# First version of the fused DLRM tower in raw Bass: embedding gathers, per-sample Gram interactions, and a three-layer top MLP with hand-written semaphores

A Trainium2 kernel in raw Bass, reviewed for correctness before it was run.

## The reference

~~~python
import numpy as np
import jax
import jax.numpy as jnp
def _softmax(x, axis=-1):
    return jax.nn.softmax(x, axis=axis)
def _gelu(x):
    return jax.nn.gelu(x, approximate=True)
def _silu(x):
    return jax.nn.silu(x)
def _sigmoid(x):
    return jax.nn.sigmoid(x)
def _layernorm(x, axis=-1, eps=1e-05):
    m = jnp.mean(x, axis=axis, keepdims=True)
    v = jnp.var(x, axis=axis, keepdims=True)
    return (x - m) / jnp.sqrt(v + eps)
def _scatter_add(tgt, idx, src, axis=0):
    return tgt.at[idx].add(src)
def _segment_sum(src, seg, n):
    return jax.ops.segment_sum(src, seg, n)
kernel_name = 'mk_dlrm_tower_d1_rec_r8_bcf234'
def setup_inputs(seed: int=0):
    np.random.seed(seed)
    _w = jnp.asarray
    def _rec_inputs():
        import jax
        import jax.numpy as jnp
        _tk = jax.random.key(seed)
        ids = jnp.stack([jax.random.randint(jax.random.fold_in(_tk, 200 + f), (512,), 0, v, jnp.int32) for f, v in enumerate([125000, 12500, 12500, 1250, 1250, 1250, 1250, 1250, 1000, 1000, 12500, 1250, 12500, 1000, 12500, 1000, 1000, 1000, 12500, 1000, 12500, 1000, 12500, 1250, 1000, 1250])], axis=1)
        tbl_0 = 0.05 * jax.random.normal(jax.random.fold_in(_tk, 500 + 0), (125000, 128), jnp.float32)
        tbl_1 = 0.05 * jax.random.normal(jax.random.fold_in(_tk, 500 + 1), (12500, 128), jnp.float32)
        tbl_2 = 0.05 * jax.random.normal(jax.random.fold_in(_tk, 500 + 2), (12500, 128), jnp.float32)
        tbl_3 = 0.05 * jax.random.normal(jax.random.fold_in(_tk, 500 + 3), (1250, 128), jnp.float32)
        tbl_4 = 0.05 * jax.random.normal(jax.random.fold_in(_tk, 500 + 4), (1250, 128), jnp.float32)
        tbl_5 = 0.05 * jax.random.normal(jax.random.fold_in(_tk, 500 + 5), (1250, 128), jnp.float32)
        tbl_6 = 0.05 * jax.random.normal(jax.random.fold_in(_tk, 500 + 6), (1250, 128), jnp.float32)
        tbl_7 = 0.05 * jax.random.normal(jax.random.fold_in(_tk, 500 + 7), (1250, 128), jnp.float32)
        tbl_8 = 0.05 * jax.random.normal(jax.random.fold_in(_tk, 500 + 8), (1000, 128), jnp.float32)
        tbl_9 = 0.05 * jax.random.normal(jax.random.fold_in(_tk, 500 + 9), (1000, 128), jnp.float32)
        tbl_10 = 0.05 * jax.random.normal(jax.random.fold_in(_tk, 500 + 10), (12500, 128), jnp.float32)
        tbl_11 = 0.05 * jax.random.normal(jax.random.fold_in(_tk, 500 + 11), (1250, 128), jnp.float32)
        tbl_12 = 0.05 * jax.random.normal(jax.random.fold_in(_tk, 500 + 12), (12500, 128), jnp.float32)
        tbl_13 = 0.05 * jax.random.normal(jax.random.fold_in(_tk, 500 + 13), (1000, 128), jnp.float32)
        tbl_14 = 0.05 * jax.random.normal(jax.random.fold_in(_tk, 500 + 14), (12500, 128), jnp.float32)
        tbl_15 = 0.05 * jax.random.normal(jax.random.fold_in(_tk, 500 + 15), (1000, 128), jnp.float32)
        tbl_16 = 0.05 * jax.random.normal(jax.random.fold_in(_tk, 500 + 16), (1000, 128), jnp.float32)
        tbl_17 = 0.05 * jax.random.normal(jax.random.fold_in(_tk, 500 + 17), (1000, 128), jnp.float32)
        tbl_18 = 0.05 * jax.random.normal(jax.random.fold_in(_tk, 500 + 18), (12500, 128), jnp.float32)
        tbl_19 = 0.05 * jax.random.normal(jax.random.fold_in(_tk, 500 + 19), (1000, 128), jnp.float32)
        tbl_20 = 0.05 * jax.random.normal(jax.random.fold_in(_tk, 500 + 20), (12500, 128), jnp.float32)
        tbl_21 = 0.05 * jax.random.normal(jax.random.fold_in(_tk, 500 + 21), (1000, 128), jnp.float32)
        tbl_22 = 0.05 * jax.random.normal(jax.random.fold_in(_tk, 500 + 22), (12500, 128), jnp.float32)
        tbl_23 = 0.05 * jax.random.normal(jax.random.fold_in(_tk, 500 + 23), (1250, 128), jnp.float32)
        tbl_24 = 0.05 * jax.random.normal(jax.random.fold_in(_tk, 500 + 24), (1000, 128), jnp.float32)
        tbl_25 = 0.05 * jax.random.normal(jax.random.fold_in(_tk, 500 + 25), (1250, 128), jnp.float32)
        _rk = jax.random.fold_in(_tk, 7)
        r_dense_features = -0.000520686 + 1.00062 * jax.random.normal(jax.random.fold_in(_rk, 101), (512, 128), jnp.float32)
        W_top1 = 0.0405887 * jax.random.normal(jax.random.fold_in(_tk, 801), (607, 512), jnp.float32)
        W_top2 = 0.0441942 * jax.random.normal(jax.random.fold_in(_tk, 802), (512, 256), jnp.float32)
        W_top3 = 0.0625 * jax.random.normal(jax.random.fold_in(_tk, 803), (256, 1), jnp.float32)
        b_top1 = jnp.zeros((512,), jnp.float32)
        b_top2 = jnp.zeros((256,), jnp.float32)
        return (r_dense_features, ids, tbl_0, tbl_1, tbl_2, tbl_3, tbl_4, tbl_5, tbl_6, tbl_7, tbl_8, tbl_9, tbl_10, tbl_11, tbl_12, tbl_13, tbl_14, tbl_15, tbl_16, tbl_17, tbl_18, tbl_19, tbl_20, tbl_21, tbl_22, tbl_23, tbl_24, tbl_25, W_top1, b_top1, W_top2, b_top2, W_top3)
    r_dense_features, ids, tbl_0, tbl_1, tbl_2, tbl_3, tbl_4, tbl_5, tbl_6, tbl_7, tbl_8, tbl_9, tbl_10, tbl_11, tbl_12, tbl_13, tbl_14, tbl_15, tbl_16, tbl_17, tbl_18, tbl_19, tbl_20, tbl_21, tbl_22, tbl_23, tbl_24, tbl_25, W_top1, b_top1, W_top2, b_top2, W_top3 = _rec_inputs()
    def _L0_rec_setup():
        import jax, jax.numpy as jnp
        import numpy as np
        F = 26
        N = F + 1
        _TRIU_I, _TRIU_J = np.triu_indices(N, k=1)
        key = jax.random.key(seed)
        k1, k2 = jax.random.split(key)
        B, D = (2048, 128)
        dense_features = jax.random.normal(k1, (B, D), dtype=jnp.float32)
        sparse_features = jax.random.normal(k2, (B, F, D), dtype=jnp.float32)
        return {'dense_features': dense_features, 'sparse_features': sparse_features}
    _L0_rec_all = _L0_rec_setup()
    _L0_rec_in = {k: v for k, v in _L0_rec_all.items() if k in ()}
    del _L0_rec_all
    return {'r_dense_features': r_dense_features, 'ids': ids, 'tbl_0': tbl_0, 'tbl_1': tbl_1, 'tbl_2': tbl_2, 'tbl_3': tbl_3, 'tbl_4': tbl_4, 'tbl_5': tbl_5, 'tbl_6': tbl_6, 'tbl_7': tbl_7, 'tbl_8': tbl_8, 'tbl_9': tbl_9, 'tbl_10': tbl_10, 'tbl_11': tbl_11, 'tbl_12': tbl_12, 'tbl_13': tbl_13, 'tbl_14': tbl_14, 'tbl_15': tbl_15, 'tbl_16': tbl_16, 'tbl_17': tbl_17, 'tbl_18': tbl_18, 'tbl_19': tbl_19, 'tbl_20': tbl_20, 'tbl_21': tbl_21, 'tbl_22': tbl_22, 'tbl_23': tbl_23, 'tbl_24': tbl_24, 'tbl_25': tbl_25, 'W_top1': W_top1, 'b_top1': b_top1, 'W_top2': W_top2, 'b_top2': b_top2, 'W_top3': W_top3}
def reference(r_dense_features, ids, tbl_0, tbl_1, tbl_2, tbl_3, tbl_4, tbl_5, tbl_6, tbl_7, tbl_8, tbl_9, tbl_10, tbl_11, tbl_12, tbl_13, tbl_14, tbl_15, tbl_16, tbl_17, tbl_18, tbl_19, tbl_20, tbl_21, tbl_22, tbl_23, tbl_24, tbl_25, W_top1, b_top1, W_top2, b_top2, W_top3):
    import jax
    import jax.numpy as jnp
    def _L0_rec_ref(dense_features, sparse_features):
        import jax, jax.numpy as jnp
        import numpy as np
        F = 26
        N = F + 1
        _TRIU_I, _TRIU_J = np.triu_indices(N, k=1)
        combined = jnp.concatenate([dense_features[:, None, :], sparse_features], axis=1)
        interactions = jnp.einsum('bnd,bmd->bnm', combined, combined)
        interactions_flat = interactions[:, _TRIU_I, _TRIU_J]
        return jnp.concatenate([dense_features, interactions_flat], axis=1)
    e = jnp.stack([tbl_0[ids[:, 0]], tbl_1[ids[:, 1]], tbl_2[ids[:, 2]], tbl_3[ids[:, 3]], tbl_4[ids[:, 4]], tbl_5[ids[:, 5]], tbl_6[ids[:, 6]], tbl_7[ids[:, 7]], tbl_8[ids[:, 8]], tbl_9[ids[:, 9]], tbl_10[ids[:, 10]], tbl_11[ids[:, 11]], tbl_12[ids[:, 12]], tbl_13[ids[:, 13]], tbl_14[ids[:, 14]], tbl_15[ids[:, 15]], tbl_16[ids[:, 16]], tbl_17[ids[:, 17]], tbl_18[ids[:, 18]], tbl_19[ids[:, 19]], tbl_20[ids[:, 20]], tbl_21[ids[:, 21]], tbl_22[ids[:, 22]], tbl_23[ids[:, 23]], tbl_24[ids[:, 24]], tbl_25[ids[:, 25]]], axis=1)
    z = _L0_rec_ref(r_dense_features, e)
    z = z.reshape(z.shape[0], -1)
    h = jnp.concatenate([z, r_dense_features], axis=1)
    h = jnp.maximum(h @ W_top1 + b_top1, 0.0)
    h = jnp.maximum(h @ W_top2 + b_top2, 0.0)
    y = h @ W_top3
    return y
_drawn_inputs = setup_inputs
def setup_inputs(seed=0):
    import zlib
    import numpy as np
    out = dict(_drawn_inputs(seed))
    spreads = {'b_top1': (0.0, 0.1), 'b_top2': (0.0, 0.1)}
    factors = {}
    for name, (base, spread) in spreads.items():
        noise = np.random.default_rng([zlib.crc32(name.encode()), seed]).standard_normal(out[name].shape)
        drawn = base * np.exp(spread * noise) if base else spread * noise
        out[name] = jnp.asarray(drawn.astype(out[name].dtype))
    for name, factor in factors.items():
        out[name] = (out[name] * factor).astype(out[name].dtype)
    return out
~~~

## The kernel

A first version; none has passed the check yet.

The kernel gathers the 26 embedding rows of each sample with indirect DMAs, transposes them with the dense row into a feature-major buffer, and forms Gram blocks for four samples per matmul. VectorE and ScalarE copy the diagonal blocks into a packed pair layout, four slots of 32 partitions per chunk, so that the first layer becomes seven accumulating matmuls plus one for the dense part. The two dense slices of W_top1 are added once, and zero rows in the packed weights remove the unwanted pairs. Tiles of 128 samples are double-buffered, and explicit semaphores order all five engines.

~~~python
from contextlib import ExitStack
import concourse.bass as bass
from concourse import mybir
F32 = mybir.dt.float32
I32 = mybir.dt.int32
ALU = mybir.AluOpType
ACT = mybir.ActivationFunctionType
P = 128
Q = 32
NSPARSE = 26
NF = NSPARSE + 1
NSLOT = NF - 1
GS = 4
TF = 4
def dlrm_tower(nc, dense, ids, tables, w1, b1, w2, b2, w3, out):
    batch, _ = ids.shape
    nt = batch // P
    h1n = w1.shape[1]
    h2n = w2.shape[1]
    m1 = h1n // P
    m2 = h2n // P
    nc_pair = -(-NSLOT // 4)
    n_tg = -(-NF // TF)
    n_gram = P // GS
    gb = 8
    n_gb = n_gram // gb
    with ExitStack() as ctx:
        def sb(name, shape, dt=F32):
            return ctx.enter_context(nc.sbuf_tensor(name, shape, dt))
        def ps(name, shape):
            return ctx.enter_context(nc.psum_tensor(name, shape, F32))
        def sem(name):
            return ctx.enter_context(nc.semaphore(name))
        idx = sb("idx", [P, nt * NSPARSE], I32)
        ident = sb("ident", [P, P])
        dense_sb = sb("dense_sb", [P, nt, P])
        rows = sb("rows", [P, nt, NSPARSE, P])
        feat_T = sb("feat_T", [P, 2, P, Q])
        pairs = sb("pairs", [P, 2, nc_pair, P])
        w1_pair = sb("w1_pair", [P, nc_pair, h1n])
        w1_dense = sb("w1_dense", [P, 3, h1n])
        w2_sb = sb("w2_sb", [P, m1, h2n])
        vec_rows = sb("vec_rows", [m1 + 2 * m2, P])
        vec_T = sb("vec_T", [P, m1 + 2 * m2])
        b1_sb = vec_T[:, 0:m1]
        b2_sb = vec_T[:, m1:m1 + m2]
        w3_sb = vec_T[:, m1 + m2:m1 + 2 * m2]
        h1_T = sb("h1_T", [P, m1, P])
        h2_T = sb("h2_T", [P, m2, P])
        y_sb = sb("y_sb", [P, nt])
        ps_tp = ps("ps_tp", [P, 2, TF, P])
        ps_gram = ps("ps_gram", [P, 2, gb, GS, Q])
        ps_h1 = ps("ps_h1", [P, m1, P])
        ps_h2 = ps("ps_h2", [P, 512])
        idx_in = sem("idx_in")
        dense_in = sem("dense_in")
        w1_in = sem("w1_in")
        wd_in = sem("wd_in")
        w2_in = sem("w2_in")
        vec_in = sem("vec_in")
        vec_tp = sem("vec_tp")
        vec_ready = sem("vec_ready")
        ident_zero = sem("ident_zero")
        ident_ready = sem("ident_ready")
        w1_zero = sem("w1_zero")
        pad_zero = sem("pad_zero")
        wd_ready = sem("wd_ready")
        rows_in = [[sem(f"rows_in_{t}_{k}") for k in range(n_tg)] for t in range(nt)]
        tp_done = sem("tp_done")
        feat_dve = sem("feat_dve")
        feat_act = sem("feat_act")
        gram_done = sem("gram_done")
        pairs_dve = sem("pairs_dve")
        pairs_act = sem("pairs_act")
        h1_mm = sem("h1_mm")
        h1_ready = sem("h1_ready")
        h2_mm = sem("h2_mm")
        h2_ready = sem("h2_ready")
        y_mm = sem("y_mm")
        y_ready = sem("y_ready")
        out_done = sem("out_done")
        def group_features(k):
            return range(TF * k, min(TF * k + TF, NF))
        def feat_by_dve(s):
            return s // 2 + 1 if s >= 0 else 0
        def feat_by_act(s):
            return (s + 1) // 2
        block = ctx.enter_context(nc.Block())
        @block.sync
        def _(sp):
            sp.dma_start(idx[:, :], ids.rearrange("(p t) f -> p (t f)", t=nt)).then_inc(idx_in, 16)
            sp.dma_start(dense_sb[:, :, :], dense.rearrange("(p t) d -> p t d", t=nt)).then_inc(dense_in, 16)
            sp.dma_start(vec_rows[0:m1, :], b1.rearrange("(m p) -> m p", p=P)).then_inc(vec_in, 16)
            sp.dma_start(vec_rows[m1:m1 + m2, :], b2.rearrange("(m p) -> m p", p=P)).then_inc(vec_in, 16)
            sp.dma_start(vec_rows[m1 + m2:, :], w3.rearrange("(m p) n -> m (p n)", p=P)).then_inc(vec_in, 16)
            sp.wait_ge(w1_zero, 1)
            row = P
            for i in range(NSLOT):
                n = NF - 1 - i
                p0 = Q * (i % 4) + i + 1
                sp.dma_start(w1_pair[p0:p0 + n, i // 4, :], w1[row:row + n, :]).then_inc(w1_in, 16)
                row += n
            sp.dma_start(w1_dense[:, 0, :], w1[0:P, :]).then_inc(wd_in, 16)
            sp.dma_start(w1_dense[:, 1, :], w1[row:row + P, :]).then_inc(wd_in, 16)
            sp.dma_start(w2_sb[:, :, :], w2.rearrange("(m p) n -> p m n", p=P)).then_inc(w2_in, 16)
            sp.wait_ge(y_ready, nt)
            sp.dma_start(out.rearrange("(p t) o -> p (t o)", t=nt), y_sb[:, :]).then_inc(out_done, 16)
            sp.wait_ge(out_done, 16)
        @block.gpsimd
        def _(pool):
            nc.gpsimd.memset(ident[:, :], 0.0).then_inc(ident_zero, 1)
            pool.wait_ge(ident_zero, 1)
            nc.gpsimd.affine_select(out=ident[:, :], in_=ident[:, :], compare_op=ALU.not_equal, fill=1.0,
                                    base=0, pattern=[[-1, P]], channel_multiplier=1).then_inc(ident_ready, 1)
            pool.wait_ge(idx_in, 16)
            for t in range(nt):
                for f in range(NSPARSE):
                    c = t * NSPARSE + f
                    pool.indirect_dma_start(
                        rows[:, t, f, :], None, tables[f][:, :],
                        bass.IndirectOffsetOnAxis(ap=idx[:, c:c + 1], axis=0),
                    ).then_inc(rows_in[t][(f + 1) // TF], 16)
        @block.tensor
        def _(pe):
            pe.wait_ge(ident_ready, 1)
            pe.wait_ge(vec_in, 48)
            nc.tensor.transpose(ps_h2[:, 0:m1 + 2 * m2], vec_rows[:, :],
                                ident[0:m1 + 2 * m2, 0:m1 + 2 * m2]).then_inc(vec_tp, 1)
            for t in range(nt):
                for k in range(n_tg):
                    s = t * n_tg + k
                    if s == 0:
                        pe.wait_ge(dense_in, 16)
                    pe.wait_ge(rows_in[t][k], 16 * sum(n > 0 for n in group_features(k)))
                    if s >= 2:
                        if s % 2 == 0:
                            pe.wait_ge(feat_dve, feat_by_dve(s - 2))
                        else:
                            pe.wait_ge(feat_act, feat_by_act(s - 2))
                    for n in group_features(k):
                        src = dense_sb[:, t, :] if n == 0 else rows[:, t, n - 1, :]
                        last = nc.tensor.transpose(ps_tp[:, s % 2, n % TF, :], src, ident[:, :])
                    last.then_inc(tp_done, 1)
                pe.wait_ge(feat_dve, feat_by_dve(t * n_tg + n_tg - 1))
                pe.wait_ge(feat_act, feat_by_act(t * n_tg + n_tg - 1))
                if t == 0:
                    pe.wait_ge(pad_zero, 1)
                for a in range(n_gb):
                    u = t * n_gb + a
                    if u >= 2:
                        pe.wait_ge(pairs_dve, u - 1)
                        pe.wait_ge(pairs_act, u - 1)
                    for q in range(gb):
                        p0 = GS * (a * gb + q)
                        feats = feat_T[:, t % 2, p0:p0 + GS, :]
                        last = nc.tensor.matmul(ps_gram[:, u % 2, q, :, 0:NSLOT],
                                                feats.rearrange("d g n -> d (g n)"),
                                                feats[:, :, 0:NSLOT], start=True, stop=True)
                    last.then_inc(gram_done, 1)
                if t == 0:
                    pe.wait_ge(w1_in, 16 * NSLOT)
                    pe.wait_ge(wd_ready, 1)
                if t >= 1:
                    pe.wait_ge(h1_ready, m1 * t)
                for m in range(m1):
                    nc.tensor.matmul(ps_h1[:, m, :], w1_dense[:, 2, m * P:(m + 1) * P],
                                     feat_T[:, t % 2, :, 0], start=True, stop=False)
                    if m == 0:
                        pe.wait_ge(pairs_dve, n_gb * (t + 1))
                        pe.wait_ge(pairs_act, n_gb * (t + 1))
                    for c in range(nc_pair):
                        last = nc.tensor.matmul(ps_h1[:, m, :], w1_pair[:, c, m * P:(m + 1) * P],
                                                pairs[:, t % 2, c, :], start=False, stop=(c == nc_pair - 1))
                    last.then_inc(h1_mm, 1)
                if t == 0:
                    pe.wait_ge(w2_in, 16)
                    pe.wait_ge(vec_ready, 1)
                pe.wait_ge(h1_ready, m1 * (t + 1))
                if t >= 1:
                    pe.wait_ge(y_ready, t)
                for m in range(m2):
                    for c in range(m1):
                        last = nc.tensor.matmul(ps_h2[:, m * P:(m + 1) * P], w2_sb[:, c, m * P:(m + 1) * P],
                                                h1_T[:, c, :], start=(c == 0), stop=(c == m1 - 1))
                    last.then_inc(h2_mm, 1)
                pe.wait_ge(h2_ready, m2 * (t + 1))
                for c in range(m2):
                    last = nc.tensor.matmul(ps_h2[:, h2n:h2n + 1], h2_T[:, c, :], w3_sb[:, c:c + 1],
                                            start=(c == 0), stop=(c == m2 - 1))
                last.then_inc(y_mm, 1)
        def pick(copy, t, a, g, r):
            u = t * n_gb + a
            nch = len(range(r, NSLOT, 4))
            src = ps_gram[Q * g:Q * g + Q, u % 2, :, g, r:NSLOT:4].rearrange("j q c -> j c q")
            p0 = GS * a * gb + g
            dst = pairs[Q * r:Q * r + Q, t % 2, 0:nch, p0:p0 + GS * (gb - 1) + 1:GS]
            return copy(dst, src)
        @block.vector
        def _(dve):
            nc.vector.memset(w1_pair[:, :, :], 0.0).then_inc(w1_zero, 1)
            nc.vector.memset(feat_T[:, :, :, NF:Q], 0.0).then_inc(pad_zero, 1)
            dve.wait_ge(vec_tp, 1)
            nc.vector.tensor_copy(vec_T[:, :], ps_h2[:, 0:m1 + 2 * m2]).then_inc(vec_ready, 1)
            dve.wait_ge(wd_in, 32)
            nc.vector.tensor_tensor(w1_dense[:, 2, :], w1_dense[:, 0, :], w1_dense[:, 1, :],
                                    ALU.add).then_inc(wd_ready, 1)
            for t in range(nt):
                for k in range(n_tg):
                    s = t * n_tg + k
                    if s % 2 == 0:
                        dve.wait_ge(tp_done, s + 1)
                        if t >= 2:
                            dve.wait_ge(h1_mm, m1 * (t - 1))
                        cnt = len(group_features(k))
                        nc.vector.tensor_copy(
                            feat_T[:, t % 2, :, TF * k:TF * k + cnt].rearrange("d p n -> d n p"),
                            ps_tp[:, 0, 0:cnt, :]).then_inc(feat_dve, 1)
                if t >= 2:
                    dve.wait_ge(h1_mm, m1 * (t - 1))
                for a in range(n_gb):
                    dve.wait_ge(gram_done, t * n_gb + a + 1)
                    for g in range(GS // 2):
                        for r in range(4):
                            last = pick(nc.vector.tensor_copy, t, a, g, r)
                    last.then_inc(pairs_dve, 1)
                if t == 0:
                    dve.wait_ge(vec_ready, 1)
                for m in range(m2):
                    dve.wait_ge(h2_mm, m2 * t + m + 1)
                    if m == 0 and t >= 1:
                        dve.wait_ge(y_mm, t)
                    nc.vector.tensor_scalar(h2_T[:, m, :], ps_h2[:, m * P:(m + 1) * P], b2_sb[:, m:m + 1], 0.0,
                                            ALU.add, ALU.max).then_inc(h2_ready, 1)
                dve.wait_ge(y_mm, t + 1)
                nc.vector.tensor_copy(y_sb[:, t:t + 1], ps_h2[:, h2n:h2n + 1]).then_inc(y_ready, 1)
        @block.scalar
        def _(act):
            for t in range(nt):
                for k in range(n_tg):
                    s = t * n_tg + k
                    if s % 2 == 1:
                        act.wait_ge(tp_done, s + 1)
                        if t >= 2:
                            act.wait_ge(h1_mm, m1 * (t - 1))
                        cnt = len(group_features(k))
                        nc.scalar.copy(
                            feat_T[:, t % 2, :, TF * k:TF * k + cnt].rearrange("d p n -> d n p"),
                            ps_tp[:, 1, 0:cnt, :]).then_inc(feat_act, 1)
                if t >= 2:
                    act.wait_ge(h1_mm, m1 * (t - 1))
                for a in range(n_gb):
                    act.wait_ge(gram_done, t * n_gb + a + 1)
                    for g in range(GS // 2, GS):
                        for r in range(4):
                            last = pick(nc.scalar.copy, t, a, g, r)
                    last.then_inc(pairs_act, 1)
                if t == 0:
                    act.wait_ge(vec_ready, 1)
                for m in range(m1):
                    act.wait_ge(h1_mm, m1 * t + m + 1)
                    if m == 0 and t >= 1:
                        act.wait_ge(h2_mm, m2 * t)
                    nc.scalar.activation(h1_T[:, m, :], ps_h1[:, m, :], ACT.Relu,
                                         bias=b1_sb[:, m:m + 1]).then_inc(h1_ready, 1)
TABLES = [f"tbl_{f}" for f in range(NSPARSE)]
INPUTS = ["r_dense_features", "ids"] + TABLES + ["W_top1", "b_top1", "W_top2", "b_top2", "W_top3"]
def kernel(**inputs):
    import numpy as np
    import concourse.bacc as bacc
    from concourse.bass_utils import run_bass_kernel_spmd
    nc = bacc.Bacc("TRN2", target_bir_lowering=False, num_devices=1)
    arrays, ap = {}, {}
    for name in INPUTS:
        a = np.ascontiguousarray(inputs[name])
        arrays[f"in_{name}"] = a
        ap[name] = nc.dram_tensor(f"in_{name}", a.shape, mybir.dt.from_np(a.dtype), kind="ExternalInput").ap()
    out = nc.dram_tensor("out_y", (inputs["ids"].shape[0], 1), F32, kind="ExternalOutput").ap()
    dlrm_tower(nc, ap["r_dense_features"], ap["ids"], [ap[n] for n in TABLES],
               ap["W_top1"], ap["b_top1"], ap["W_top2"], ap["b_top2"], ap["W_top3"], out)
    r = run_bass_kernel_spmd(nc, [arrays], core_ids=[0])
    return r.results[0]["out_y"]
~~~

## The check

The check is the build for the chip, then a run in the instruction-level simulator with its race detector on. The run must end, and the outputs must be finite and agree with the reference within bounds. The ways it can end:

A. it passes
B. a data race: two accesses to the same memory (SBUF, PSUM or DRAM) that nothing orders, a PSUM bank conflict among them
C. a semaphore race: a wait that different increments can meet, or an increment or clear that is not ordered with a wait and can change what the wait sees
D. deadlock or hang: instructions wait on each other for ever, whether the build finds the cycle, the simulator stops, or the run times out
E. NaN or inf turns up in an output or on the way
F. wrong values: finite, but they differ from the reference by more than the check allows
G. a read of memory that was never written or still holds another tile's data, or an access out of bounds
H. the build refuses the kernel: no space, an operand or instruction that the hardware rules do not allow, or a check of the builder such as low-precision accumulation
I. the chip stops the program with an error

## The review, before the run

Sizes for batch 512: `nt`=4, `m1`=4, `m2`=2, `nc_pair`=7, `n_tg`=7, `n_gb`=4.

**Pair buffer contents (least trusted).** `pairs` is `[P, 2, 7, P]`, and only `pick` writes it. `pick` writes `pairs[Q * r:Q * r + Q, t % 2, 0:nch, ...]` with `nch = len(range(r, NSLOT, 4))`.
- For r=0 and r=1, slots 0..24 and 1..25 give nch=7.
- For r=2 and r=3, slots 2..22 and 3..23 give nch=6.
- So chunk 6 is never written on partitions 64–127, in either buffer.

The first layer reads `pairs[:, t % 2, c, :]` for every c in `range(nc_pair)`, on all 128 partitions. The only memsets are `ident`, `w1_pair` and the feature pad `feat_T[:, :, :, NF:Q]`; none covers `pairs`. `w1_pair` is zero on those rows, but zero times NaN is NaN. The c=6 matmul of t=0, m=0 sums over the partitions, so it spoils the whole of `ps_h1[:, 0, :]`. The simulator fills unwritten SBUF with NaN, so nothing hides this.

**PSUM banks.** The four tensors use 2+4+1+1 = 8 banks.
- `ps_tp` gives each slot its own bank, and each `ps_gram` buffer has two.
- DVE and ACT read the same Gram banks, but on g=0,1 and g=2,3, which are different quadrants.
- `ps_h1` is a single bank. ACT reads `ps_h1[:, m, :]` after `h1_mm >= m1*t+m+1` while PE already writes column block m+1, with nothing ordering the two.
- `ps_h2` has the same pattern between DVE and PE.

The Trainium skill's page "PSUM — Partial Sum Buffer" calls this a collision by bank and quadrant, even at disjoint columns. It is a second real fault. It can first occur only after the m=0 group, which already contains the NaN matmul.

**Accumulation bits.** Groups in `ps_h1` and `ps_h2` run one after another, so a later `start` clears the bits of a finished group only. Safe.

**Semaphore counts.**
- `rows_in` waits for 3, 4, 4, 4, 4, 4, 3 gathers, matching `(f + 1) // TF`.
- `vec_in` 48, `wd_in` 32 and `w1_in` 16·26 are full totals, so no partial wait is ambiguous.
- `feat_by_dve` and `feat_by_act` count even and odd steps correctly; t=0 gives 4 and 3.
- `pairs_dve >= u - 1` releases the Gram buffer of u−2.

**Buffer reuse.**
- `feat_T` and `pairs` are rewritten at t≥2 after `h1_mm >= m1*(t-1)`, which covers all of tile t−2.
- `h1_T` waits on `h2_mm`, `h2_T` on `y_mm`, and `ps_h2` on `y_ready`.
- The early vector transpose in `ps_h2` is released by `vec_ready`.

**Deadlock.** SP needs only `w1_zero` before the weights. DVE's `wd_in` wait therefore resolves, and PE's waits follow program order on the other engines. No cycle found.

**Indices and layout.**
- Sample = p·nt+t is consistent for ids, dense and out.
- The W_top1 pair rows end at 128+351 = 479, and the last dense slice ends at 607.
- `p0 = Q*(i%4)+i+1` matches partition 32r+j, and `p0+n` is 32r+27 at most.
- The Gram sample 32a+4q+g matches the destination step of 4, and the last slice ends at 128.

**Shapes and space.** Each Gram output is 104 columns inside one bank. SBUF use is about 121 KiB per partition. Operands are fp32 throughout, so rounding is not a concern.

The unwritten half of chunk 6 is certain from the code. What remains open is whether it is reported as a non-finite value, as an unwritten read, or after the bank conflict.

A 2%, B 23%, C 2%, D 1%, E 43%, G 25%, F 1%, H 2%, I 1%.

Forecast: E

## The result

The version read memory that it had not written, or went out of bounds.

~~~text
RuntimeError: Attempt to read data for sbuf tensor pairs (id: 11) accessed memory that's partially uninitialized
~~~

## The repair

A later version passed the same check. Against the failing version:

~~~diff
--- before.py
+++ after.py
@@ -144,7 +144,7 @@
                 pe.wait_ge(feat_dve, feat_by_dve(t * n_tg + n_tg - 1))
                 pe.wait_ge(feat_act, feat_by_act(t * n_tg + n_tg - 1))
                 if t == 0:
-                    pe.wait_ge(pad_zero, 1)
+                    pe.wait_ge(pad_zero, 2)
                 for a in range(n_gb):
                     u = t * n_gb + a
                     if u >= 2:
@@ -171,7 +171,7 @@
                     for c in range(nc_pair):
                         last = nc.tensor.matmul(ps_h1[:, m, :], w1_pair[:, c, m * P:(m + 1) * P],
                                                 pairs[:, t % 2, c, :], start=False, stop=(c == nc_pair - 1))
-                    last.then_inc(h1_mm, 1)
+                last.then_inc(h1_mm, 1)
                 if t == 0:
                     pe.wait_ge(w2_in, 16)
                     pe.wait_ge(vec_ready, 1)
@@ -182,7 +182,7 @@
                     for c in range(m1):
                         last = nc.tensor.matmul(ps_h2[:, m * P:(m + 1) * P], w2_sb[:, c, m * P:(m + 1) * P],
                                                 h1_T[:, c, :], start=(c == 0), stop=(c == m1 - 1))
-                    last.then_inc(h2_mm, 1)
+                last.then_inc(h2_mm, 1)
                 pe.wait_ge(h2_ready, m2 * (t + 1))
                 for c in range(m2):
                     last = nc.tensor.matmul(ps_h2[:, h2n:h2n + 1], h2_T[:, c, :], w3_sb[:, c:c + 1],
@@ -199,6 +199,7 @@
         def _(dve):
             nc.vector.memset(w1_pair[:, :, :], 0.0).then_inc(w1_zero, 1)
             nc.vector.memset(feat_T[:, :, :, NF:Q], 0.0).then_inc(pad_zero, 1)
+            nc.vector.memset(pairs[Q * (NSLOT - 4 * (nc_pair - 1)):P, :, nc_pair - 1, :], 0.0).then_inc(pad_zero, 1)
             dve.wait_ge(vec_tp, 1)
             nc.vector.tensor_copy(vec_T[:, :], ps_h2[:, 0:m1 + 2 * m2]).then_inc(vec_ready, 1)
             dve.wait_ge(wd_in, 32)
@@ -210,13 +211,13 @@
                     if s % 2 == 0:
                         dve.wait_ge(tp_done, s + 1)
                         if t >= 2:
-                            dve.wait_ge(h1_mm, m1 * (t - 1))
+                            dve.wait_ge(h1_mm, t - 1)
                         cnt = len(group_features(k))
                         nc.vector.tensor_copy(
                             feat_T[:, t % 2, :, TF * k:TF * k + cnt].rearrange("d p n -> d n p"),
                             ps_tp[:, 0, 0:cnt, :]).then_inc(feat_dve, 1)
                 if t >= 2:
-                    dve.wait_ge(h1_mm, m1 * (t - 1))
+                    dve.wait_ge(h1_mm, t - 1)
                 for a in range(n_gb):
                     dve.wait_ge(gram_done, t * n_gb + a + 1)
                     for g in range(GS // 2):
@@ -225,10 +226,10 @@
                     last.then_inc(pairs_dve, 1)
                 if t == 0:
                     dve.wait_ge(vec_ready, 1)
+                dve.wait_ge(h2_mm, t + 1)
+                if t >= 1:
+                    dve.wait_ge(y_mm, t)
                 for m in range(m2):
-                    dve.wait_ge(h2_mm, m2 * t + m + 1)
-                    if m == 0 and t >= 1:
-                        dve.wait_ge(y_mm, t)
                     nc.vector.tensor_scalar(h2_T[:, m, :], ps_h2[:, m * P:(m + 1) * P], b2_sb[:, m:m + 1], 0.0,
                                             ALU.add, ALU.max).then_inc(h2_ready, 1)
                 dve.wait_ge(y_mm, t + 1)
@@ -241,13 +242,13 @@
                     if s % 2 == 1:
                         act.wait_ge(tp_done, s + 1)
                         if t >= 2:
-                            act.wait_ge(h1_mm, m1 * (t - 1))
+                            act.wait_ge(h1_mm, t - 1)
                         cnt = len(group_features(k))
                         nc.scalar.copy(
                             feat_T[:, t % 2, :, TF * k:TF * k + cnt].rearrange("d p n -> d n p"),
                             ps_tp[:, 1, 0:cnt, :]).then_inc(feat_act, 1)
                 if t >= 2:
-                    act.wait_ge(h1_mm, m1 * (t - 1))
+                    act.wait_ge(h1_mm, t - 1)
                 for a in range(n_gb):
                     act.wait_ge(gram_done, t * n_gb + a + 1)
                     for g in range(GS // 2, GS):
@@ -256,10 +257,10 @@
                     last.then_inc(pairs_act, 1)
                 if t == 0:
                     act.wait_ge(vec_ready, 1)
+                act.wait_ge(h1_mm, t + 1)
+                if t >= 1:
+                    act.wait_ge(h2_mm, t)
                 for m in range(m1):
-                    act.wait_ge(h1_mm, m1 * t + m + 1)
-                    if m == 0 and t >= 1:
-                        act.wait_ge(h2_mm, m2 * t)
                     nc.scalar.activation(h1_T[:, m, :], ps_h1[:, m, :], ACT.Relu,
                                          bias=b1_sb[:, m:m + 1]).then_inc(h1_ready, 1)
 TABLES = [f"tbl_{f}" for f in range(NSPARSE)]
~~~

## Which parts matter

Each of these was run through the same check:

- the repair without its part at lines 147 to 147 (from `pe.wait_ge(pad_zero, 1)`) of the failing version: passed the check
- only the part of the repair at lines 147 to 147 (from `pe.wait_ge(pad_zero, 1)`) of the failing version: deadlocked ("DeadlockException: Deadlock detected! / simulate(): machine quiescent with 64 timeline(s) still parked — deadlock: /   core 0 I-1163: parked on SemWait { wait: SyncWait { sync_type: semaphore, id: 144, ant_name: Some("gram_done"), wait_mode: sem_ge_imm, wait_value: Some(1), wait_reg: None }, receive_overhead_ns: 8 }")
- only the part of the repair at lines 202 to 213 (from `dve.wait_ge(vec_tp, 1)`) of the failing version: failed with a data race ("PsumBankConflict: PSUM bank conflict (core 0): Activation READ(ps_h1) and the earlier PE WRITE(ps_h1) both use PSUM bank 6, partitions 0-31, and nothing orders them: the earlier instruction is PE instruction #78 and engine Activation is only synchronized with PE instructions through #68. Two engines may not access one 2048-byte PSUM bank within the same 32-partition quadrant at the same time, reads included and whether or not their bytes overlap (here partitions 0-127 on PE and 0-127 on Activation): the bank is one single-ported RAM per partition and the")
- the repair without its part at lines 202 to 213 (from `dve.wait_ge(vec_tp, 1)`) of the failing version: deadlocked ("DeadlockException: Deadlock detected! / simulate(): machine quiescent with 64 timeline(s) still parked — deadlock: /   core 0 I-1159: parked on SemWait { wait: SyncWait { sync_type: semaphore, id: 144, ant_name: Some("gram_done"), wait_mode: sem_ge_imm, wait_value: Some(1), wait_reg: None }, receive_overhead_ns: 8 }")
- the repair without its part at lines 219 to 219 (from `dve.wait_ge(h1_mm, m1 * (t - 1))`) of the failing version: deadlocked ("DeadlockException: Deadlock detected! / simulate(): machine quiescent with 17 timeline(s) still parked — deadlock: /   core 0 I-1057: parked on SemWait { wait: SyncWait { sync_type: semaphore, id: 147, ant_name: Some("h1_mm"), wait_mode: sem_ge_imm, wait_value: Some(4), wait_reg: None }, receive_overhead_ns: 11 }")
- the repair without its part at lines 228 to 244 (from `for m in range(m2):`) of the failing version: deadlocked ("DeadlockException: Deadlock detected! / simulate(): machine quiescent with 37 timeline(s) still parked — deadlock: /   core 0 I-1000: parked on DeviceAcquire { device: Engine { engine: DVE, component: WAIT_STAGE }, role: OTHER, parts: DeviceParts { mask: 65535, mode: 0 } }")

## Why

**The fault.** `pairs` is `[P, 2, nc_pair, P]` with `nc_pair` = 7, and in the failing version only `pick` writes it. `pick` writes partitions `Q * r:Q * r + Q` and chunks `0:nch`, where `nch = len(range(r, NSLOT, 4))` and `NSLOT` is 26. That is 7 chunks for r=0 and r=1, but 6 for r=2 and r=3. Chunk 6 on partitions 64–127 is therefore never written, in either buffer.

The first layer reads `pairs[:, t % 2, c, :]` on all 128 partitions for every c in `range(nc_pair)`. Chunks 0–5 are complete by then: all four r, all 32 partitions of each, and all 128 columns are copied. The first bad read in code order is t=0, m=0, c=6. Half of that operand is written, which fits "partially uninitialized" and the named tensor `pairs`. The message itself names no matmul.

Nothing can fail on `ps_h1` earlier. ACT's first read of it waits for `h1_mm` ≥ 1, which comes from the last matmul of the m=0 group, and that matmul is the bad read.

**The line that removes it.** The new memset covers `pairs[Q * (NSLOT - 4 * (nc_pair - 1)):P, :, nc_pair - 1, :]`, which is partitions 64–127 of chunk 6 in both buffers. This is a cure: the bytes get a defined value, zero. The matching `w1_pair` rows are zero too, since chunk 6 holds slots i=24 and i=25 alone, on partitions 25–26 and 58. The sum is unchanged.

The part at lines 202 to 213, run alone, gets past the read and stops on a bank conflict instead. That part also changes the wait at line 213, but that wait acts only at t≥2 and cannot affect the first read.

**Line 147.** Raising `pad_zero` to 2 is not needed to pass the check: the repair without it passed. PE waits for `pairs_dve` before the pair matmuls, and DVE issues those increments after the memset. Without the memset, the wait for 2 has one increment. PE then stops before the Gram loop, and the waiters on `gram_done` ≥ 1 never go on. Both runs with the wait and without the memset deadlocked there.

**The second fault.** The part with the memset leaves a bank conflict on `ps_h1`: ACT reads block m while PE writes later blocks of the same bank. Counting one vector transpose, 27 feature transposes, 32 Gram matmuls and 8 for m=0 gives 68. That is the number the message says ACT is synchronized through, if the tool counts only these instructions, from one. On that count, #78 is the second matmul of m=2.

The repair moves `last.then_inc(h1_mm, 1)` out of the m loop, so ACT starts only when the whole bank is written. The `h2_mm` move does the same for the two second-layer blocks in `ps_h2`. No run shows a conflict on `ps_h2`; the code has the same pattern.

**The waits that follow the new counts.**
- With line 219 left as it was, DVE at t=2 waits for `h1_mm` ≥ 4, ahead of its copies into `pairs`. Two trips have given 2. PE, in the Gram loop of t=2 at a=2, waits for `pairs_dve` ≥ 9 and has 8. PE's next `h1_mm` increment lies after that wait, so each waits for the other.
- With lines 228 to 244 left as they were, PE at t=0 gives `h2_mm` = 1 and then waits for `h2_ready` ≥ 2. DVE gives `h2_ready` = 1 at m=0 and then waits for `h2_mm` ≥ 2 at m=1. This is read from the code. The printed line shows only an instruction waiting for DVE's wait stage.

**Not settled.** The `h1_mm` changes without the `h2_mm` changes, together with the memset, were not run. The other changed lines were not tested one by one.

## On a chip

The result would depend on leftover bytes: a finite leftover is multiplied by the zero rows of `w1_pair` and adds nothing, while a NaN or inf pattern would spoil every first-layer sum of the sample in its column. This rests on the code and fp32 arithmetic; nothing shown says what SBUF holds at kernel start. The `ps_h1` conflict behind it is a separate fault, and the Trainium skill's page on PSUM says that on hardware such a collision raises an error and returns wrong data.

## The review in hindsight

The review named the cause exactly and chose another letter. Its deciding step was the count "For r=2 and r=3, slots 2..22 and 3..23 give nch=6", set against the read of every chunk on all 128 partitions, with the check that no memset covers `pairs`.

The letter E rests on "zero times NaN is NaN", which is true but decides the report only if the run continues past the operand fetch. The matmul must read `pairs` before any NaN can reach `ps_h1`, so a tool that checks reads stops one step earlier. The review did leave this open in its closing paragraph and gave G 25%; the kernel's code alone does not say which report comes first.

Its second finding was also right for `ps_h1`; no run tested it for `ps_h2`. It said the `ps_h1` conflict "can first occur only after the m=0 group", and the run with the memset part alone failed on that bank.

## What to carry to other kernels

When a packed buffer's last chunk is ragged, compare the written extent of every partition group with the full extent the consumer reads. Zero weights do not excuse an unwritten operand; write the pad itself. When a semaphore moves from one increment per block to one per trip, recompute every wait on it: in the runs above, leaving old waits in place deadlocked. After curing the first fault, look for the next one on the same path, such as one engine reading a PSUM bank while PE still fills other columns of it.
